# A change to a kernel

A Trainium2 kernel in raw Bass for eight cores. Each change is traced through the code before it is run; then its result is given, and at the end why.

## The inputs

From the reference program:

~~~python
kernel_name = 'mk_recurrent_d1_jaxref_r8_6a5a20'
~~~

The reference program's inputs, by name, type and shape, before any split over the cores:

~~~text
L0_attn_hidden_states: float32 [4, 1024, 256]
L0_attn_Wq: float32 [256, 2048]
L0_attn_bq: float32 [2048]
L0_attn_Wcmp: float32 [256, 1]
L0_attn_bcmp: float32 [1]
L0_attn_Wk: float32 [256, 128]
L0_attn_bk: float32 [128]
L0_attn_Wv: float32 [256, 128]
L0_attn_bv: float32 [128]
L0_attn_Wlk: float32 [256, 2048]
L0_attn_blk: float32 [2048]
L0_attn_Wlv: float32 [256, 2048]
L0_attn_blv: float32 [2048]
L0_attn_qn_w: float32 [128]
L0_attn_kn_w: float32 [128]
L0_attn_Wo: float32 [2048, 256]
L0_attn_bo: float32 [256]
L0_ffn_W1: float32 [1024, 256]
L0_ffn_W2: float32 [256, 1024]
L0_ffn_W3: float32 [1024, 256]
~~~

## The kernel

This version passes the check below. Parts that the changes do not touch are left out, as marked.

~~~python
from contextlib import ExitStack
import concourse.bass as bass
from concourse import mybir
F32, F16, BF16 = mybir.dt.float32, mybir.dt.float16, mybir.dt.bfloat16
ALU, ACT, AX = mybir.AluOpType, mybir.ActivationFunctionType, mybir.AxisListType
B, S, HID, NH, D, FF = 4, 1024, 256, 16, 128, 1024
CORES = 8
PARTS = CORES // B
P = 128
RATIO, TOPK = 4, 8
HALF = D // 4
ROT = 2 * HALF
KC = HID // P
# ... lines 14 to 25 left out
CHUNKS = tuple(-(-n // P) for n in SEEN)
MS = [sum(SEEN[i] - CUT[i] for i in range(t)) for t in range(QT + 1)]
FC = FF // P
W = 512
TILES = NH * QT
# ... lines 31 to 34 left out
LAG_EXP, LAG_SEL, LAG_SCALE, LAG_TURN, LAG_PV = 1, 2, 3, 4, 5
# ... lines 36 to 38 left out
FWHT_SCALE = float(FF) ** -0.5
# ... lines 40 to 46 left out
    return out, at
SM, SM_COLS = layout((("kw", D), ("qw", D), ("kws", ROT), ("qws", ROT), ("wcmp", HID), ("bcmp", 1), ("bk", D),
                      ("wkv", KC * 2 * D), ("bv", D), ("bo", HID), ("bvt", NH), ("qwt", 1), ("kwt", 1)))
CS, CS_COLS = layout((("ident", P), ("keep", P), ("next", P), ("group", CT), ("had", P), ("natural", C // P * C)))
BF, BF_COLS = layout((("ident", P), ("mask_l", 2 * 2 * P), ("mask_s", MS[QT])))
ET = C // P
TAB_K, TAB_E, TAB_Q = 0, KT, KT + ET
TAB = KT + ET + QT
def chain():
    out = []
    for q in range(QUADS):
        g, t = divmod(q, QT)
        if t == 0:
            out += [(KEY, g, 0, QT * q - 5), (KEY, g, 1, QT * q - 4)]
        else:
            out += [(KEY, g, t + 1, QT * q - 4)]
        out += [(QRY, g, t, QT * q - 2)]
    return out
CHAIN = chain()
UNIT = {c[0:3]: n for n, c in enumerate(CHAIN)}
AHEAD = {"project": 5, "square": 4, "rotate": 4, "sum": 3, "factor": 2, "scale": 1, "turn": 0}
VSTEP = (2, 3, 6, 10, 14)
SPLIT_HI = {(0, 0): -12, (0, 1): -11, (1, 0): -14, (1, 1): -13, (2, 0): -6, (2, 1): -5}
START, LAST = -1, TILES + LAG_PV + 1
PROJ, TURN, VAL, HAD, FFU, DOWN, WOUT = range(7)
# ... lines 72 to 80 stand in the diff
WARM = 22
def timetable():
    jobs = {m: [] for m in range(START, LAST)}
    for n, (_, _, _, ready) in enumerate(CHAIN):
        for kind, m in ((TURN, ready), (PROJ, ready - AHEAD["project"])):
            if m >= 0:
                jobs[m].append((kind, n))
    for g in range(NG):
        for j in range(KT):
            jobs[g * QT * HG + VSTEP[j]].append((VAL, g * KT + j))
    for m in jobs:
        jobs[m].sort(key=lambda j: (j[0] != TURN, j[0], j[1]))
# ... lines 93 to 104 stand in the diff
    ctx = ExitStack()
    with ctx:
        def sb(name, shape, dt):
            return ctx.enter_context(nc.sbuf_tensor(name, shape, dt))
        def bank(name):
            return ctx.enter_context(nc.psum_tensor(name, [P, W], F32))
        def sem(name):
            return ctx.enter_context(nc.semaphore(name))
        w2f = sb("w2f", [P, FC, HID], F32)
        wof = sb("wof", [P, NH, HID], F32)
        stg = [sb("stage0", [P, KC * FF], F32), sb("stage1", [P, KC * FF], F32)]
        w1f, w3f = (stg[n][:, :].rearrange("p (k f) -> p k f", k=KC) for n in range(2))
        xio = stg[0][:, 0:QT * HID].rearrange("p (t h) -> p t h", t=QT)
        f_z = stg[0][:, QT * HID:2 * QT * HID].rearrange("p (t h) -> p t h", t=QT)
        gate = stg[1][:, 0:QT * HID].rearrange("p (t h) -> p t h", t=QT)
        sums = sb("sums", [P, QT, HID], F32)
        sml = sb("sml", [P, SM_COLS], F32)
        cs = sb("cs", [P, CS_COLS], F32)
        mask_words = sb("mask_words", [P, BF_COLS // 2], F32)
        identb, mask_l, mask_s = (mask_words[:, :].bitcast(BF16)[:, a:b] for a, b in BF.values())
        mask_l = mask_l.rearrange("p (n k) -> p n k", n=2)
        ones_f = sb("ones_f", [P, P], F32)
        eps_c = sb("eps_c", [P, 3], F32)
        tabc, tabs = sb("tabc", [P, TAB, ROT], F32), sb("tabs", [P, TAB, ROT], F32)
        plain_w = sb("plain_w", [P, 1], F32)
# ... lines 130 to 152 left out
        also, _ = layout((("tables", (KT + ET + QT) * 3 * HALF), ("y", C), ("sq", C), ("t1", ET * ROT), ("t2", ET * ROT), ("r", ET),
                          ("s", ET)))
# ... lines 155 to 178 left out
        hid = sb("hid", [P, HALVES * FC, HW], F32)
        c_cv = hid[:, HALVES * FC - 1, :].rearrange(by_tile, e=ET)
        f_th = sb("f_th", [P, 2, HW], F32)
        f_a, f_g = sb("f_a", [P, HID], F32), sb("f_g", [P, HID], F32)
        def par(name, rows=slice(0, P)):
            a, b = SM[name]
            return sml[rows, a:b]
        def cst(name, rows=slice(0, P)):
            a, b = CS[name]
            return cs[rows, a:b]
        ident, keep, following = cst("ident"), cst("keep"), cst("next")
        natural = cst("natural").rearrange("p (e c) -> p e c", e=ET)
        wkv = par("wkv").rearrange("p (k d) -> p k d", k=KC)
        def over_heads(row, n=HG):
            return row.rearrange("p (o d) -> p o d", o=1).broadcast_to([P, n, row.shape[1]])
        def per_head(col, n=HG, width=D):
            return col.rearrange("p (h o) -> p h o", o=1).broadcast_to([P, n, width])
        J = [bank("proj0"), bank("proj1"), bank("proj2")]
        SC = [bank("score0"), bank("score1"), bank("score2")]
        T = bank("turn")
        X = bank("context")
        LG, WT = slice(0, RATIO * NT), slice(RATIO * NT, RATIO * NT + NT)
        late_in = sem("late_in")
        consts_in, small_in, tables_in, spread_in, masks_in = (
            sem("consts_in"), sem("small_in"), sem("tables_in"), sem("spread_in"), sem("masks_in"))
        x_in = [sem("x_in0"), sem("x_in1")]
# ... lines 205 to 211 stand in the diff
        bv_done = sem("bv_done")
        ln_stats, ln_aggr, ln_log, ln_rstd, xn_rows = (
            sem("ln_stats"), sem("ln_aggr"), sem("ln_log"), sem("ln_rstd"), sem("xn_rows"))
        xt_done, xth_done, xtl_done = sem("xt_done"), sem("xth_done"), sem("xtl_done")
        xqt_done, xqh_done, xqf_done, xql_done = sem("xqt_done"), sem("xqh_done"), sem("xqf_done"), sem("xql_done")
        lg_done, lt_done, c_step, lw_sub, lw_exp, lw_done, wt_done, bd_done, ent_done, ent_copied = (
            sem("lg_done"), sem("lt_done"), sem("c_step"), sem("lw_sub"), sem("lw_exp"), sem("lw_done"),
            sem("wt_done"), sem("bd_done"), sem("ent_done"), sem("ent_copied"))
        cv_rows, cv_turned, cv_done = sem("cv_rows"), sem("cv_turned"), sem("cv_done")
        ckv_done, ck_sq, ck_log, ck_rstd, ck_step, ck_turned, ckh_done, comp_done = (
            sem("ckv_done"), sem("ck_sq"), sem("ck_log"), sem("ck_rstd"), sem("ck_step"), sem("ck_turned"),
            sem("ckh_done"), sem("comp_done"))
        w_hi = [sem("wq_hi"), sem("wk_hi"), sem("wv_hi")]
        w_lo = [sem("wq_lo"), sem("wk_lo"), sem("wv_lo")]
        proj_done, biased, squared, summed = sem("proj_done"), sem("biased"), sem("squared"), sem("summed")
        fac_log, fac_done, q_negated = sem("fac_log"), sem("fac_done"), sem("q_negated")
        rot_parts, rotated, k_scaled = sem("rot_parts"), sem("rotated"), sem("k_scaled")
        hi_done, lo_done, v_done = sem("hi_done"), sem("lo_done"), sem("v_done")
        scores_done, top8_done, locmax_done, max_done, exp_done = (
            sem("scores_done"), sem("top8_done"), sem("locmax_done"), sem("max_done"),
            sem("exp_done"))
        sum_sel, den_done, sel_done, p_ready, turned, pt_ready, pv_done, ctx_done = (
            sem("sum_sel"), sem("den_done"), sem("sel_done"), sem("p_ready"), sem("turned"), sem("pt_ready"),
            sem("pv_done"), sem("ctx_done"))
        th_done, gate_done, hid_done = sem("th_done"), sem("gate_done"), sem("hid_done")
        fth_done, y_done, s_done, z_done, base_done, tile_done = (
            sem("fth_done"), sem("y_done"), sem("s_done"), sem("z_done"), sem("base_done"), sem("tile_done"))
        psc_ready, logistic_step = sem("psc_ready"), sem("logistic_step")
        def bank_of(kind, n):
            return J[PLACE[kind, n] % len(J)]
        def sparse_cols(t):
            return SEEN[t]
        def split_tile(m):
            q, h = divmod(m, HG)
            return (q, *divmod(q, QT), h)
        def keys_before(g, j):
            return ((g - 1) * QT + min(j, QT - 1)) * HG + HG
        def k_count(g, j):
            return g * KT + j + 1
        ROWS = ((KS0, NT), (0, KS0))
        GROUPS = ((3, 4, 5, 6, 7), (0, 1, 2))
        QUERY_BANK = (SC[2], X)
        def key_rows_bank(n):
            return (T[:, 0:KC * P].rearrange("p (k r) -> p k r", k=KC), slice(0, KC), slice(W, KVR)) if n == KC else \
                (SC[n][:, :], n, slice(0, W))
        CONTEXT_AFTER = {q * HG + HG - 1: q for q in range(QUADS)}
        paced = {nc.vector.engine: sem("dve_paced"), nc.gpsimd.engine: sem("pool_paced")}
        def by_itself(eng):
            eng.sem_inc(paced[eng.engine], 1)
        block = ctx.enter_context(nc.Block())
        @block.sync
        def _(sp):
            def load_rows(n):
                a, b = ROWS[n]
                sp.dma_start(xrow[:, a:b, :],
                             x[a * P:b * P, :].rearrange("(t p) h -> p t h", p=P)).then_inc(x_in[n], 16)
            def load_weights(g, a):
                if g:
                    sp.wait_ge(w_lo[a], KC * g)
                sp.dma_start(wst[:, a, :, :].rearrange("p k d -> p (k d)"),
                             wqkv[g * P:g * P + P, a * KC * W:(a + 1) * KC * W]).then_inc(w_in[a], 16)
            def load_bias(g, a):
# ... lines 274 to 279 stand in the diff
            load_weights(0, 1)
            load_rows(1)
# ... lines 282 to 295 stand in the diff
            sp.wait_ge(ckv_done, 1)
            sp.dma_start(wof[:, :, :].rearrange("p h d -> p (h d)"), wo).then_inc(wo_in, 16)
            load_weights(1, 2)
            for g in range(1, NG):
                load_bias(g, 1)
                if g + 1 < NG:
                    load_weights(g + 1, 1)
                load_bias(g, 0)
                if g == 2:
                    sp.wait_ge(proj_done, PLACE[FFU, HALVES * FC - 1] + 1)
                    sp.dma_start(stg[0][:, :], w2t).then_inc(w2_in, 16)
                if g + 1 < NG:
                    load_weights(g + 1, 0)
                    load_weights(g + 1, 2)
            sp.wait_ge(had_step, 6)
            sp.dma_start(xio[:, :, :], xown.rearrange("(t p) h -> p t h", p=P)).then_inc(xr_in, 16)
            for t in range(QT):
                sp.wait_ge(tile_done, t + 1)
                sp.dma_start(out[t * P:t * P + P, :], xio[:, t, :]).then_inc(o_out, 16)
            sp.wait_ge(o_out, 16 * QT)
        @block.gpsimd
        def _(pool):
            def weights_low(g, a, k):
                pool.wait_ge(w_hi[a], g * KC + k + 1)
                pool.tensor_tensor(wcl[:, g % 2, a, k, :], wst[:, a, k, :], wch[:, g % 2, a, k, :],
                                   ALU.subtract).then_inc(w_lo[a], 1)
            def rotate(n):
# ... lines 323 to 330 left out
                pool.tensor_tensor(rot1[:, :, :], of[:, :, 0:ROT], over_heads(tabc[:, tab, :]),
                                   ALU.mult).then_inc(rot_parts, 1)
                halves = of[:, :, 0:ROT].rearrange("p h (a d) -> p h a d", a=2)
                turned_tab = tabs[:, tab:tab + 1, :].rearrange("p o (a d) -> p o a d", a=2)
                pool.tensor_tensor(rot2[:, :, :, :], halves[:, :, ::-1, :], turned_tab.broadcast_to([P, HG, 2, HALF]),
                                   ALU.mult).then_inc(rot_parts, 1)
# ... lines 337 to 340 left out
            def k_scale(n):
                pool.wait_ge(fac_done, n + 1)
                pool.wait_ge(rotated, n + 1)
                to = y[:, n % YB, :, :]
                pool.tensor_tensor(to, to, per_head(rk[:, n % FB, :]), ALU.mult).then_inc(k_scaled, 1)
            def scale(m):
# ... lines 347 to 352 left out
                pool.tensor_scalar(prob[:, h, C:W], prob[:, h, C:W], rden[:, h, 1:2], 1.0,
                                   ALU.mult, ALU.mult).then_inc(p_ready, 1)
            def base(t):
# ... lines 356 to 358 left out
                pool.tensor_tensor(sums[:, t, :], sums[:, t, :], gate[:, t, :], ALU.mult).then_inc(z_done, 1)
                pool.wait_ge(z_done, t + 1)
                pool.tensor_tensor(xio[:, t, :], xio[:, t, :], sums[:, t, :], ALU.add).then_inc(base_done, 1)
            def hadamard_stage(n, minus):
                src, dst = stg[n % 2], stg[1 - n % 2]
                r = (1 << n) * HID
                a = src[:, :].rearrange("p (g two r) -> p g two r", two=2, r=r)
# ... lines 366 to 371 left out
                    pool.tensor_tensor(o[:, :, 1, :], a[:, :, 0, :], a[:, :, 1, :], ALU.subtract).then_inc(had_step, 1)
                else:
                    pool.tensor_tensor(o[:, :, 0, :], a[:, :, 0, :], a[:, :, 1, :], ALU.add).then_inc(had_step, 1)
            def rope_tables(first, of, count, w, ws, done):
                at = slice(first, first + count)
                four = [P, count, 2, HALF]
                flat = "p t a d -> p t (a d)"
                def by_row(name):
                    return par(name)[:, 0:ROT].rearrange("p (o a d) -> p o a d", o=1, a=2).broadcast_to(four)
                cos = angles[:, of:of + count, 0:1, :].broadcast_to(four)
                pool.tensor_tensor(tabc[:, at, 0:ROT].rearrange("p t (a d) -> p t a d", a=2), cos, by_row(w),
                                   ALU.mult).then_inc(done, 1)
                pool.tensor_tensor(tabs[:, at, :].rearrange("p t (a d) -> p t a d", a=2), angles[:, of:of + count, 1:3, :],
                                   by_row(ws), ALU.mult).then_inc(done, 1)
            pool.memset(eps_c[:, 0:1], LN_EPS)
            pool.memset(eps_c[:, 1:2], RMS_EPS)
            pool.memset(eps_c[:, 2:3], RMS_EPS * D).then_inc(set_done, 1)
            pool.memset(ones_f[:, :], 1.0).then_inc(set_done, 1)
            pool.memset(plain_w[0:ROT, :], 1.0).then_inc(plain_one, 1)
            pool.memset(prob[:, :, :], 0.0).then_inc(set_done, 1)
            for k in range(KC):
                weights_low(0, 1, k)
            pool.wait_ge(tables_in, 16)
            pool.wait_ge(small_in, 16)
            rope_tables(TAB_K, 0, KT + ET, "kw", "kws", tabk_ready)
# ... lines 397 to 405 stand in the diff
            k_scale(3)
            rotate(4)
            for k in range(KC):
                weights_low(0, 2, k)
            for m in range(LAST):
                if 0 <= m - LAG_SCALE < TILES:
                    scale(m - LAG_SCALE)
                for n in units_at("scale", m):
                    if CHAIN[n][0] == KEY:
                        k_scale(n)
                for n in units_at("rotate", m):
                    rotate(n)
                for (a, k), at in SPLIT_HI.items():
                    for g in range(NG):
                        if g and m == g * QT * HG + at + 1:
                            weights_low(g, a, k)
                if m in BUTTERFLY_STEPS:
                    hadamard_stage(*divmod(BUTTERFLY_STEPS.index(m), 2))
                if m in BASE_STEPS:
                    base(BASE_STEPS.index(m))
        @block.scalar
        def _(act):
            def weights_high(g, a, k):
                act.wait_ge(w_in[a], 16 * (g + 1))
                if g >= 2:
                    last = PLACE[VAL, (g - 1) * KT - 1] if a == 2 else PLACE[PROJ, UNIT[(QRY, KEY)[a], g - 2, (QT - 1, KT - 1)[a]]]
# ... lines 432 to 439 left out
            def v_rows(n):
                act.wait_ge(proj_done, PLACE[VAL, n] + 1)
                g, j = divmod(n, KT)
# ... lines 443 to 446 left out
            def factors(n):
                kind, g, t, _ = CHAIN[n]
                act.wait_ge(summed, n + 1)
                if kind == QRY:
                    at = (g * QT + t) % QB
                    first, to = nrq[:, at, :], rq[:, at, :]
                    act.activation(first, ss[:, n % FB, :], ACT.Ln, bias=eps_c[:, 2:3]).then_inc(fac_log, 1)
                else:
                    first = to = rk[:, n % FB, :]
                    act.activation(first, ss[:, n % FB, :], ACT.Ln, bias=eps_c[:, 1:2], scale=1.0 / D).then_inc(fac_log, 1)
                act.wait_ge(fac_log, n + 1)
                act.activation(to, first, EXP, scale=-0.5).then_inc(fac_done, 1)
            def q_negate(n):
                _, g, t, _ = CHAIN[n]
                at = (g * QT + t) % QB
                act.wait_ge(fac_done, n + 1)
                act.activation(nrq[:, at, :], rq[:, at, :], ACT.Copy, scale=-1.0).then_inc(q_negated, 1)
            def high(n):
                kind, g, j, _ = CHAIN[n]
                act.wait_ge(proj_done, PLACE[TURN, n] + 1)
# ... lines 467 to 475 left out
                of = bank_of(TURN, n)[:, :].rearrange("p (h d) -> p h d", h=HG)
# ... lines 477 to 507 left out
            def hidden_gate(n):
                place = PLACE[FFU, n]
                act.wait_ge(proj_done, place + 1)
                if n >= 2:
                    act.wait_ge(gate_done, n - 1)
                logistic(f_th[:, n % 2, :], bank_of(FFU, n)[:, 0:HW], 1.0, th_done)
# ... lines 514 to 519 left out
            def turned_rows(m):
# ... lines 521 to 524 left out
                cols = (CHUNKS[split_tile(m)[2]] + 2) * P
                act.activation(pt[:, i, 0:cols], T[:, 0:cols], ACT.Copy).then_inc(pt_ready, 1)
# ... lines 527 to 532 left out
            def rows_high(n):
                of, k, cols = key_rows_bank(n)
                act.wait_ge(xt_done, n + 1)
                act.activation(xnh[:, k, cols], of, ACT.Copy).then_inc(xth_done, 1)
# ... lines 537 to 542 left out
            def block_exp():
                act.wait_ge(lw_sub, 1)
                act.activation(c_lw[:, :, :], c_lw[:, :, :], EXP).then_inc(lw_exp, 1)
# ... lines 546 to 552 left out
            def compressed_norms():
                act.wait_ge(ck_step, 2)
                act.activation(c_r[:, :], c_s[:, :], ACT.Ln, bias=eps_c[:, 1:2], scale=1.0 / D).then_inc(ck_log, 1)
                act.wait_ge(ck_log, 1)
                act.activation(c_r[:, :], c_r[:, :], EXP, scale=-0.5).then_inc(ck_rstd, 1)
            def compressed_high():
                act.wait_ge(ck_turned, 1)
                act.activation(ckh[:, :], T[:, 0:C], ACT.Copy).then_inc(ckh_done, 1)
            def compressed_values():
                act.wait_ge(cv_turned, 1)
                act.activation(cvf[:, :, :], X[:, 0:C].rearrange("p (e d) -> p e d", e=ET),
                               ACT.Copy).then_inc(cv_done, 1)
            def plain_weights():
                rows = slice(ROT, D)
                act.activation(plain_w[rows, :], par("qwt", rows), ACT.Copy, scale=par("kwt", rows)).then_inc(plain_done, 1)
            act.wait_ge(set_done, 2)
            act.preload_act_table_set(LOG_EXP)
            norm_factors(0)
            for k in range(KC):
                weights_high(0, 1, k)
            for n in range(KC + 1):
                rows_high(n)
            norm_factors(1)
            for k in range(KC):
                queries_high(k)
# ... lines 578 to 613 stand in the diff
                    scale(m - LAG_SCALE)
                if 0 <= m - LAG_EXP < TILES:
                    exps(m - LAG_EXP)
                for n in units_at("factor", m):
                    factors(n)
                for (a, k), at in SPLIT_HI.items():
                    for g in range(NG):
                        if g and m == g * QT * HG + at:
                            weights_high(g, a, k)
                for kind, n in JOBS[m]:
                    if kind == VAL:
                        v_rows(n)
                    elif kind == TURN:
                        high(n)
                    elif kind in (HAD, FFU, DOWN):
                        {HAD: hadamard_rows, FFU: hidden_gate, DOWN: output_gate}[kind](n)
                for n in units_at("square", m):
                    squares(n)
                for n in units_at("factor", m):
                    if CHAIN[n][0] == QRY:
                        q_negate(n)
                if 0 <= m - LAG_TURN < TILES:
                    turned_rows(m - LAG_TURN)
        @block.vector
        def _(dve):
            def add_bias(n):
                kind, g, j, _ = CHAIN[n]
                a = int(kind == KEY)
                dve.wait_ge(b_in[a], 16 * (g + 1))
                dve.wait_ge(proj_done, PLACE[PROJ, n] + 1)
                if n >= YB:
                    dve.wait_ge(proj_done, PLACE[TURN, n - YB] + 1)
                dve.tensor_tensor(y[:, n % YB, :, :].rearrange("p h d -> p (h d)"), bank_of(PROJ, n)[:, :],
                                  qkb_in[:, a, :], ALU.add).then_inc(biased, 1)
# ... lines 648 to 650 left out
            def low(n):
# ... lines 652 to 658 left out
                of = bank_of(TURN, n)[:, :].rearrange("p (h d) -> p h d", h=HG)
                if kind == QRY:
# ... lines 661 to 663 left out
                    dve.scalar_tensor_tensor(l, of, plain_w[:, 0:1], h, ALU.mult, ALU.subtract).then_inc(lo_done, 1)
# ... lines 665 to 691 left out
            def shift(m):
                (q, _, _, h), i = split_tile(m), m % 2
                dve.wait_ge(locmax_done, m + 1)
                dve.tensor_scalar(nm[:, i, :], st[:, i, 0:9:8], 0.1 * NEG, nrq[:, q % QB, h:h + 1], ALU.max,
                                  ALU.mult).then_inc(max_done, 1)
            def select(m):
# ... lines 698 to 700 left out
                dve.scalar_tensor_tensor(prob[:, h, 0:ns], marked[:, i, 0:ns], 0.5 * PICKED, SC[m % 3][:, 0:ns],
                                         ALU.is_ge, ALU.mult, accum_out=den[:, i, 0:1]).then_inc(sum_sel, 1)
            def guard(m):
                i = m % 2
                dve.wait_ge(sum_sel, m + 1)
                dve.tensor_scalar(den[:, i, :], den[:, i, :], DEN_MIN, 2.0, ALU.max, ALU.mult).then_inc(den_done, 1)
            def factors(m):
                dve.wait_ge(den_done, m + 1)
                dve.reciprocal(rden[:, m % HG, :], den[:, m % 2, :]).then_inc(sel_done, 1)
# ... lines 710 to 717 left out
            def normalise_rows(n):
                dve.wait_ge(ln_rstd, n + 1)
                for t in GROUPS[n]:
                    dve.tensor_scalar(xrow[:, t, :], xrow[:, t, :], lnm[:, t, 0:1], lnr[:, t:t + 1], ALU.subtract,
                                      ALU.mult).then_inc(xn_rows, 1)
            def rows_low(n):
                of, k, cols = key_rows_bank(n)
                dve.wait_ge(xth_done, n + 1)
                dve.tensor_tensor(xnl[:, k, cols], of, xnh[:, k, cols], ALU.subtract).then_inc(xtl_done, 1)
# ... lines 727 to 729 left out
            def row_logits(first, last):
                dve.wait_ge(small_in, 16)
                dve.wait_ge(xn_rows, last)
                for n in range(first, last):
# ... lines 734 to 736 left out
                    dve.tensor_tensor_reduce(c_dot[:, n % 2, :], xrow[:, t, :], par("wcmp"), 1.0, 0.0, ALU.mult, ALU.add,
# ... lines 738 to 741 left out
            def logits_less_maxima():
                dve.wait_ge(lt_done, 1)
                dve.tensor_scalar(c_lw[:, :, :].rearrange("c r t -> c (r t)"), X[0:CT, LG], par("bcmp", slice(0, CT)),
# ... lines 745 to 750 left out
            def block_weights():
# ... lines 752 to 756 left out
                dve.tensor_tensor(c_lw[:, :, :], c_lw[:, :, :], over_block(c_gr[:, :]), ALU.mult).then_inc(lw_done, 1)
            def block_diagonal():
                dve.wait_ge(wt_done, 1)
                dve.tensor_tensor(c_bd[:, :, :], X[:, WT].rearrange("p (t o) -> p t o", o=1).broadcast_to([P, NT, CT]),
                                  cst("group").rearrange("p (o c) -> p o c", o=1).broadcast_to([P, NT, CT]),
                                  ALU.mult).then_inc(bd_done, 1)
            ends = slice(KVR, TAB)
# ... lines 764 to 769 left out
                dve.tensor_tensor(c_cv[:, :, :], rows[:, :, D:2 * D], over_heads(par("bv"), ET),
                                  ALU.add).then_inc(cv_rows, 1)
            def rotate_entries():
                dve.wait_ge(ck_sq, 1)
                dve.tensor_reduce(c_s[:, :], c_sq[:, :, :], AX.X, ALU.add).then_inc(ck_step, 1)
                dve.wait_ge(tabk_ready, 2)
                dve.tensor_tensor(c_t1[:, :, :], c_y[:, :, 0:ROT], tabc[:, TAB_E:TAB_E + ET, :],
                                  ALU.mult).then_inc(ck_step, 1)
                pairs = "p e (a d) -> p e a d"
                halves = c_y[:, :, 0:ROT].rearrange(pairs, a=2)
                dve.tensor_tensor(c_t2[:, :, :].rearrange(pairs, a=2), halves[:, :, ::-1, :],
                                  tabs[:, TAB_E:TAB_E + ET, :].rearrange(pairs, a=2), ALU.mult).then_inc(ck_step, 1)
                dve.wait_ge(ck_step, 4)
                dve.tensor_tensor(c_y[:, :, 0:ROT], c_t1[:, :, :], c_t2[:, :, :], ALU.add).then_inc(ck_step, 1)
                dve.wait_ge(ck_rstd, 1)
                dve.wait_ge(ck_step, 5)
                dve.tensor_tensor(c_y[:, :, :], c_y[:, :, :], per_head(c_r[:, :], ET), ALU.mult).then_inc(ck_step, 1)
            def compressed_low():
                dve.wait_ge(ckh_done, 1)
                dve.tensor_tensor(ckl[:, :], T[:, 0:C], ckh[:, :], ALU.subtract).then_inc(comp_done, 1)
            def hidden(n):
                bank_ = bank_of(FFU, n)
                dve.wait_ge(th_done, n + 1)
                if n:
# ... lines 794 to 800 stand in the diff
                                         ALU.mult).then_inc(y_done, 1)
            def attention_sum(n):
                g, t = divmod(n, QT)
                dve.wait_ge(proj_done, PLACE[WOUT, n] + 1)
                if g:
                    dve.wait_ge(s_done, n - QT + 1)
                before = sums[:, t, :] if g else par("bo")
                dve.tensor_tensor(sums[:, t, :], bank_of(WOUT, n)[:, 0:HID], before, ALU.add).then_inc(s_done, 1)
            def last_share(t):
                n = (NG - 1) * QT + t
                dve.wait_ge(proj_done, PLACE[WOUT, n] + 1)
                dve.wait_ge(y_done, t + 1)
                dve.tensor_tensor(f_z[:, t, :], bank_of(WOUT, n)[:, 0:HID], gate[:, t, :], ALU.mult).then_inc(s_done, 1)
            def result(t):
                dve.wait_ge(s_done, (NG - 1) * QT + t + 1)
                dve.wait_ge(base_done, t + 1)
                dve.tensor_tensor(xio[:, t, :], f_z[:, t, :], xio[:, t, :], ALU.add).then_inc(tile_done, 1)
            row_statistics(0)
            normalise_rows(0)
            row_statistics(1)
            for n in range(KC + 1):
                rows_low(n)
            normalise_rows(1)
            row_logits(0, 4)
            queries_low(0)
            add_bias(0)
            queries_low(1)
            row_logits(4, 5)
# ... lines 829 to 853 stand in the diff
                if sel:
                    select(m - LAG_SEL)
                if new:
                    top8(m)
                if sel:
                    guard(m - LAG_SEL)
                if new:
                    mark(m)
                if sel:
                    factors(m - LAG_SEL)
                if new:
                    shift(m)
                if m == 0:
                    sum_squares(4)
                    add_bias(5)
                for kind, n in JOBS[m]:
                    if kind == PROJ:
                        add_bias(n)
                    elif kind == TURN:
                        low(n)
                    elif kind in (FFU, DOWN):
                        {FFU: hidden, DOWN: gating}[kind](n)
                    elif kind == WOUT:
                        if n < (NG - 1) * QT:
                            attention_sum(n)
# ... lines 879 to 886 left out
        def _(pe):
            def split_product(out_, lhs, rhs, start, stop):
                pairs = ((lhs[0], rhs[0]), (lhs[0], rhs[1]), (lhs[1], rhs[0]))
                for n, (l, r) in enumerate(pairs):
                    ins = pe.matmul(out_, l, r, start=start and n == 0, stop=stop and n == 2)
                return ins
            def project(n):
                kind, g, j, _ = CHAIN[n]
                bank_ = turn_of(PROJ, n)
                a, xh, xl = (1, xnh, xnl) if kind == KEY else (0, xqh, xql)
                if g == 0:
                    if kind == QRY:
                        pe.wait_ge(xql_done, KC)
                    else:
                        pe.wait_ge(xtl_done, KC + 1)
                pe.wait_ge(w_lo[a], KC * (g + 1))
                rows = slice(j * P, j * P + P)
                for k in range(KC):
                    ins = split_product(bank_[:, :], (xh[:, k, rows], xl[:, k, rows]),
                                        (wch[:, g % 2, a, k, :], wcl[:, g % 2, a, k, :]), k == 0, k == KC - 1)
                ins.then_inc(proj_done, 1)
            def project_values(n):
                g, j = divmod(n, KT)
                bank_ = turn_of(VAL, n)
                pe.wait_ge(w_lo[2], KC * (g + 1))
                rows = slice(j * P, j * P + P)
                for k in range(KC):
                    ins = split_product(bank_[:, :], (xnh[:, k, rows], xnl[:, k, rows]),
                                        (wch[:, g % 2, 2, k, :], wcl[:, g % 2, 2, k, :]), k == 0, k == KC - 1)
                ins.then_inc(proj_done, 1)
            def turn_heads(n):
                kind, g, j, _ = CHAIN[n]
                bank_ = turn_of(TURN, n)
                if kind == KEY:
                    pe.wait_ge(k_scaled, k_count(g, j))
                else:
                    pe.wait_ge(rotated, n + 1)
                for h in range(HG):
                    ins = pe.matmul(bank_[:, h * P:h * P + P], y[:, n % YB, h, :], ident, start=(h == 0),
                                    stop=(h == HG - 1), is_transpose=True)
                ins.then_inc(proj_done, 1)
            def scores(m):
# ... lines 929 to 938 left out
                keys = slice(t * P, t * P + 2 * P)
                split_product(to[:, C:W], qs, (kh[:, h, keys], kl[:, h, keys]), True, True).then_inc(scores_done, 1)
            def turn(m):
# ... lines 942 to 947 left out
                for n, b in enumerate(blocks):
# ... lines 949 to 951 left out
            def values(m):
# ... lines 953 to 960 left out
                jobs = [cvf[:, n, :] for n in range(CHUNKS[t])] + [vf[:, t, h, :], vf[:, t + 1, h, :]]
                for n, v in enumerate(jobs):
                    cols = slice(n * P, n * P + P)
                    ins = pe.matmul(X[:, h * P:h * P + P], v, pt[:, i, cols], start=(n == 0),
                                    stop=(n == len(jobs) - 1))
# ... lines 966 to 1011 left out
                                        start=(k == 0), stop=(k == KC - 1))
                ins.then_inc(ckv_done, 1)
            def turn_compressed():
                pe.wait_ge(ck_step, 6)
                for e in range(ET):
                    ins = pe.matmul(T[:, 0:C], c_y[:, e, :], natural[:, e, :], start=(e == 0), stop=(e == ET - 1))
                ins.then_inc(ck_turned, 1)
            def order_values():
                pe.wait_ge(cv_rows, 1)
                for to in range(ET):
                    for e in range(ET):
                        ins = pe.matmul(X[:, to * P:to * P + P], natural[:, e, to * P:to * P + P], c_cv[:, e, :],
                                        start=(e == 0), stop=(e == ET - 1))
                ins.then_inc(cv_turned, 1)
            def turn_of(kind, n):
                place = PLACE[kind, n]
                if place >= len(J):
                    before, k = ORDER[place - len(J)]
                    done = {PROJ: biased, TURN: lo_done, VAL: v_done, HAD: had_done, FFU: hid_done, DOWN: y_done,
                            WOUT: s_done}[before]
                    pe.wait_ge(done, k + 1)
                return J[place % len(J)]
            def hadamard(n):
                bank_ = turn_of(HAD, n)
                pe.wait_ge(had_step, 6)
# ... lines 1037 to 1046 stand in the diff
                rows = slice(half * HW, half * HW + HW)
                for i, w in enumerate((w1f, w3f)):
                    for k in range(KC):
                        ins = pe.matmul(bank_[:, i * HW:i * HW + HW], w[:, k, hcol], xqf[:, k, rows], start=(k == 0),
                                        stop=(k == KC - 1))
                ins.then_inc(proj_done, 1)
# ... lines 1053 to 1059 stand in the diff
                ins.then_inc(proj_done, 1)
            def attention_out(q):
                bank_ = turn_of(WOUT, q)
                pe.wait_ge(ctx_done, q + 1)
                if q == 0:
                    pe.wait_ge(wo_in, 16)
                for h in range(HG):
                    ins = pe.matmul(bank_[:, 0:HID], ctx_f[:, q % 2, h, :], wof[:, q // QT * HG + h, :], start=(h == 0),
                                    stop=(h == HG - 1))
                ins.then_inc(proj_done, 1)
            def keep_warm(n, where):
                for _ in range(n):
                    pe.matmul(where[:, 0:P], ones_f[:, :], ones_f[:, :], start=True, stop=True)
            pe.wait_ge(set_done, 2)
            keep_warm(WARM, J[2])
# ... lines 1075 to 1102 stand in the diff
            project(4)
            project(5)
            for m in range(LAST):
                for kind, n in JOBS[m]:
                    {PROJ: project, TURN: turn_heads, VAL: project_values, HAD: hadamard, FFU: up, DOWN: down,
                     WOUT: attention_out}[kind](n)
                if 0 <= m - LAG_PV < TILES:
                    values(m - LAG_PV)
                if 0 <= m - LAG_TURN < TILES:
                    turn(m - LAG_TURN)
                if 0 <= m + 1 < TILES:
                    scores(m + 1)
def shape_constants(part):
    import numpy as np
    f4 = np.float32
    token = np.arange(S).reshape(NT, P)
    keys, mine = token[list(ORDER_OF[part][KS0:])].reshape(-1), token[list(QUERY_OF[part])].reshape(-1)
    inv = f4(1) / (10000.0 ** (np.arange(HALF) * (2.0 / ROT))).astype(f4)
    order = token[list(ORDER_OF[part])].reshape(-1)[RATIO - 1::RATIO]
    where = np.concatenate([keys, order, mine]).astype(f4)
    ang = (where[:, None] * inv[None, :]).astype(f4).astype(np.float64)
    cos, sin = np.cos(ang), np.sin(ang)
    tables = np.stack([cos, -sin, sin], 1).astype(f4).reshape(TAB, P, 3 * HALF).transpose(1, 0, 2).reshape(P, -1)
    tables = np.ascontiguousarray(tables)
# ... lines 1127 to 1156 left out
def kernel(**inputs):
# ... lines 1158 to 1172 left out
    shared = {
# ... lines 1174 to 1176 left out
        "w1t": rows(np.ascontiguousarray(g["L0_ffn_W1"].T)),
        "w3t": rows(np.ascontiguousarray(g["L0_ffn_W3"].T)),
# ... lines 1179 to 1181 left out
    hidden = a("hidden_states")
    maps = []
    for core in range(CORES):
        b, part = divmod(core, PARTS)
        consts, spread, tables, masks = shape_constants(part)
        by_tile = hidden[b].reshape(NT, P, HID)
# ... lines 1188 to 1196 left out
    for core in range(CORES):
        b, part = divmod(core, PARTS)
        whole[b, list(QUERY_OF[part])] = r.results[core]["out"].reshape(QT, P, HID)
    return whole.reshape(B, S, HID)
~~~

## The check

Each version is built for the chip and then run in the instruction-level simulator with its race detector on. The run must end, and the outputs must be finite and agree with the reference within bounds. A version can fail by a data race, a semaphore race, a deadlock, NaN or inf, wrong values, a read of memory that it has not written, or a refusal by the build. The simulator fills memory that was never written with NaN and refuses most reads of bytes that still belong to an earlier tile.

## Change 1, to the kernel above

~~~diff
--- before.py
+++ after.py
@@ -72,9 +72,9 @@
 HALVES = 2
 HW = OWN // HALVES
 HT = HW // P
-FILL = 5
+FILL = 7
 STEPS = {HAD: (38, 39, 40, 41), DOWN: (50, 54, 57, 60),
-         FFU: (START,) * FILL + (1, 3, 5, 7, 9, 11, 13, 15, 17, 19, 21),
+         FFU: (START,) * FILL + (5, 7, 9, 11, 13, 15, 17, 19, 21),
          WOUT: tuple(QT * q + 10 for q in range(QUADS - 1)) + (LAST - 1,)}
 BUTTERFLY_STEPS = (25, 27, 29, 31, 33, 35)
 BASE_STEPS = (56, 57, 61, 64)
@@ -93,12 +93,15 @@
     for kind, steps in STEPS.items():
         for n, m in enumerate(steps):
             jobs[m].append((kind, n))
-    jobs[START] = [(PROJ, 0), (PROJ, 1), (FFU, 0), (FFU, 1), (FFU, 2), (TURN, 0), (TURN, 1), (PROJ, 2), (FFU, 3),
-                   (FFU, 4), (TURN, 2), (PROJ, 3), (PROJ, 4), (PROJ, 5)]
+    jobs[START] = [(PROJ, 0), (PROJ, 1), (FFU, 0), (FFU, 1), (FFU, 2), (FFU, 3), (FFU, 4), (TURN, 0), (TURN, 1),
+                   (PROJ, 2), (FFU, 5), (PROJ, 3), (FFU, 6), (TURN, 2), (PROJ, 4), (PROJ, 5)]
     return jobs
 JOBS = timetable()
 ORDER = [j for m in sorted(JOBS) for j in JOBS[m]]
 PLACE = {j: n for n, j in enumerate(ORDER)}
+def up_of(n):
+    side, r = divmod(n, HALVES * FC // 2)
+    return r // (FC // 2), side * (FC // 2) + r % (FC // 2)
 def units_at(task, m):
     return [n for n, c in enumerate(CHAIN) if c[3] - AHEAD[task] == m]
 def program(nc, x, xown, wqkv, qkb, wo, w1t, w3t, w2t, small, consts, spread, tables, masks, out):
@@ -205,7 +208,7 @@
         w_in = [sem("wq_in"), sem("wk_in"), sem("wv_in")]
         b_in = [sem("bq_in"), sem("bk_in")]
         w2_in, wo_in, xr_in, o_out = sem("w2_in"), sem("wo_in"), sem("xr_in"), sem("o_out")
-        stage_in = [sem("stage_in%d" % i) for i in range(2)]
+        stage_in = [sem("stage_in%d" % i) for i in range(4)]
         set_done, tabk_ready, tabq_ready = sem("set_done"), sem("tabk_ready"), sem("tabq_ready")
         had_step, had_done = sem("had_step"), sem("had_done")
         plain_one, plain_done = sem("plain_one"), sem("plain_done")
@@ -274,6 +277,11 @@
                 if g:
                     sp.wait_ge(biased, UNIT[(QRY, KEY)[a], g - 1, (QT - 1, KT - 1)[a]] + 1)
                 sp.dma_start(qkb_in[:, a, :], qkb[g * P:g * P + P, a * W:a * W + W]).then_inc(b_in[a], 16)
+            def load_up(side):
+                cols = slice(side * FF // 2, (side + 1) * FF // 2)
+                for n, src in enumerate((w1t, w3t)):
+                    sp.dma_start((w1f, w3f)[n][:, :, cols],
+                                 src.rearrange("p (k f) -> p k f", k=KC)[:, :, cols]).then_inc(stage_in[2 * side + n], 16)
             late, had = SM["wkv"][0], CS["had"][0]
             load_rows(0)
             sp.dma_start(cs[:, 0:had], consts[:, 0:had]).then_inc(consts_in, 16)
@@ -282,14 +290,14 @@
             sp.dma_start(sml[:, 0:late], small[:, 0:late]).then_inc(small_in, 16)
             load_bias(0, 1)
             sp.dma_start(scrap("tables"), tables).then_inc(tables_in, 16)
-            for n, src in enumerate((w1t, w3t)):
-                sp.dma_start(stg[n][:, :], src).then_inc(stage_in[n], 16)
+            load_up(0)
+            load_weights(0, 0)
             sp.dma_start(c_spread, spread).then_inc(spread_in, 16)
-            load_weights(0, 0)
             load_bias(0, 0)
             sp.dma_start(sml[:, late:SM_COLS], small[:, late:SM_COLS]).then_inc(late_in, 16)
             sp.dma_start(cs[:, had:CS_COLS], consts[:, had:CS_COLS]).then_inc(late_in, 16)
             sp.dma_start(mask_words[:, :], masks).then_inc(masks_in, 16)
+            load_up(1)
             load_weights(0, 2)
             load_weights(1, 1)
             load_weights(1, 0)
@@ -397,9 +405,9 @@
             rotate(0)
             rotate(1)
             k_scale(0)
-            k_scale(1)
             for k in range(KC):
                 weights_low(0, 0, k)
+            k_scale(1)
             rope_tables(TAB_Q, TAB_Q, QT, "qw", "qws", tabq_ready)
             rotate(2)
             rotate(3)
@@ -578,36 +586,38 @@
                 queries_full(k)
             squares(0)
             squares(1)
+            hidden_gate(0)
             factors(0)
-            block_exp()
             for k in range(KC):
                 weights_high(0, 0, k)
-            hidden_gate(0)
+            hidden_gate(1)
             factors(1)
-            hidden_gate(1)
+            block_exp()
             hidden_gate(2)
             act.wait_ge(late_in, 32)
             act.activation(bvh[:, :], par("bvt"), ACT.Copy, scale=0.5).then_inc(bv_done, 1)
             plain_weights()
+            hidden_gate(3)
+            hidden_gate(4)
             copy_entries()
             high(0)
             high(1)
             squares(2)
             compressed_squares()
-            hidden_gate(3)
             compressed_norms()
-            factors(2)
-            q_negate(2)
-            hidden_gate(4)
+            hidden_gate(5)
             compressed_high()
-            compressed_values()
             act.wait_ge(plain_one, 1)
             act.wait_ge(plain_done, 1)
             high(2)
+            compressed_values()
             squares(3)
+            factors(2)
+            q_negate(2)
+            hidden_gate(6)
+            factors(3)
             for k in range(KC):
                 weights_high(0, 2, k)
-            factors(3)
             squares(4)
             for m in range(LAST):
                 if 0 <= m - LAG_SCALE < TILES:
@@ -794,7 +804,8 @@
                     dve.wait_ge(hid_done, n)
                 dve.tensor_tensor(f_a[:, :], f_th[:, n % 2, :], bank_[:, 0:HW], ALU.mult).then_inc(gate_done, 1)
                 dve.wait_ge(gate_done, n + 1)
-                dve.tensor_tensor(hid[:, n, :], f_a[:, :], bank_[:, HW:2 * HW], ALU.mult).then_inc(hid_done, 1)
+                half, j = up_of(n)
+                dve.tensor_tensor(hid[:, half * FC + j, :], f_a[:, :], bank_[:, HW:2 * HW], ALU.mult).then_inc(hid_done, 1)
             def gating(t):
                 dve.wait_ge(fth_done, t + 1)
                 dve.scalar_tensor_tensor(gate[:, t, :], bank_of(DOWN, t)[:, 0:HID], FWHT_SCALE, f_g[:, :], ALU.mult,
@@ -829,25 +840,27 @@
             add_bias(1)
             row_logits(5, NT)
             sum_squares(0)
+            hidden(0)
             logits_less_maxima()
             sum_squares(1)
             block_weights()
-            hidden(0)
+            hidden(1)
             block_diagonal()
-            hidden(1)
             hidden(2)
+            hidden(3)
+            hidden(4)
             low(0)
             low(1)
             add_bias(2)
             compressed_rows()
-            hidden(3)
             rotate_entries()
+            hidden(5)
+            add_bias(3)
             sum_squares(2)
-            hidden(4)
             compressed_low()
             low(2)
-            add_bias(3)
             sum_squares(3)
+            hidden(6)
             add_bias(4)
             for m in range(LAST):
                 sel, new = 0 <= m - LAG_SEL < TILES, 0 <= m < TILES
@@ -1037,10 +1050,10 @@
                 pe.matmul(bank_[:, :], cst("had"), stg[1][:, n * W:n * W + W], start=True,
                           stop=True).then_inc(proj_done, 1)
             def up(n):
-                half, j = divmod(n, FC)
+                half, j = up_of(n)
                 bank_ = turn_of(FFU, n)
-                if n == 0:
-                    for staged in stage_in:
+                if j % (FC // 2) == 0 and half == 0:
+                    for staged in stage_in[2 * j // (FC // 2):2 * j // (FC // 2) + 2]:
                         pe.wait_ge(staged, 16)
                     pe.wait_ge(xqf_done, KC)
                 hcol = slice(j * P, j * P + P)
@@ -1053,7 +1066,7 @@
             def down(t):
                 bank_ = turn_of(DOWN, t)
                 rows = slice(t % HT * P, t % HT * P + P)
-                pe.wait_ge(hid_done, (t // HT + 1) * FC)
+                pe.wait_ge(hid_done, HALVES * FC)
                 pe.wait_ge(had_done, KC * FF // W)
                 for j in range(FC):
                     ins = pe.matmul(bank_[:, 0:HID], hid[:, t // HT * FC + j, rows], w2f[:, j, :], start=(j == 0), stop=(j == FC - 1))
@@ -1075,28 +1088,28 @@
             pe.wait_ge(consts_in, 16)
             key_rows()
             query_rows()
-            keep_warm(6, J[2])
             pe.wait_ge(set_done, 3)
             project(0)
             project(1)
-            keep_warm(8, J[2])
             up(0)
+            up(1)
             turn_logits()
-            up(1)
+            up(2)
+            up(3)
             weights_by_row()
-            up(2)
+            up(4)
             entries(range(0, NT // 2))
             entries(range(NT // 2, NT))
             turn_heads(0)
             turn_heads(1)
             project(2)
             compressed_rows()
-            up(3)
-            up(4)
+            up(5)
+            project(3)
+            up(6)
             turn_compressed()
+            turn_heads(2)
             order_values()
-            turn_heads(2)
-            project(3)
             pe.wait_ge(comp_done, 1)
             pe.wait_ge(masks_in, 16)
             scores(0)
~~~

### Trace

1. The diff, in order.
 - `FILL` 5 to 7, with FFU steps now 5..21.
 - `jobs[START]` reordered.
 - `up_of` added.
 - `stage_in` grows from 2 to 4.
 - `load_up(side)` loads column halves of `w1f`/`w3f`. `load_weights(0, 0)` moves earlier and `load_up(1)` comes after the masks.
 - Pool: `k_scale(1)` goes behind `weights_low(0, 0, k)`.
 - ACT and DVE prologues reordered with `hidden_gate`/`hidden` 5 and 6 added.
 - `hidden` writes `hid[:, half * FC + j, :]`.
 - `up` uses `up_of` and waits by side. `down` waits for `HALVES * FC`.
 - PE prologue reordered, with two `keep_warm` calls removed.

2. Timetable. The FFU tuple has 7 START entries plus 9 steps (5, 7, ..., 21), 16 in all, equal to `HALVES * FC`. The old one had 5 + 11 = 16. Jobs 7 to 15 keep their old steps; only 5 and 6 leave steps 1 and 3. `jobs[START]` holds 16 jobs: P0 P1 F0 F1 F2 F3 F4 T0 T1 P2 F5 P3 F6 T2 P4 P5. The PE text issues project 0, 1, up 0, 1, 2, 3, 4, turn_heads 0, 1, project 2, up 5, project 3, up 6, turn_heads 2, project 4, 5. The two agree, so each `PLACE + 1` names the right increment of `proj_done`.

3. `up_of`. n=0..3 give half 0, j 0..3; n=4..7 give half 1, j 0..3; n=8..11 give half 0, j 4..7; n=15 gives (1, 7). Slots are 0-3, 8-11, 4-7, 12-15, each once. Does `down` read a slot too early? `down(0)` reads 0..7, complete only after n=11; its wait is now `hid_done >= 16`, met by n=15 at step 21, while DOWN starts at 50. `hidden` chains on `hid_done >= n`, so the count is faithful.

4. Staging. `load_up(0)` writes columns 0..511 and increments stage_in[0] and [1]; `load_up(1)` writes 512..1023 and increments [2] and [3]. In `up`, n=0 has j=0, half=0 and takes slice [0:2]. n=4 has half 1 and no wait, but it reads j=0 already covered on the same queue. n=8 has j=4, half 0: `2 * 4 // 4` = 2, slice [2:4]. Reads for j 0..3 stop at column 511, disjoint from the second pair of DMAs. Each semaphore has a single DMA and full 16. The later `w2t` DMA into `stg[0]` still waits for `PLACE[FFU, 15] + 1`, behind the n=8 waits. `xqf_done` is met before n=0.

5. Banks and `turn_of`. Places map modulo 3. Place 3 (F1, J0) waits biased 1; 4 (F2) biased 2; 5 (F3, J2) hid_done 1; 6 (F4) hid_done 2; 7 (T0) hid_done 3; 8 (T1) hid_done 4; 9 (P2) hid_done 5; 10 (F5) lo_done 1; 11 (P3) lo_done 2; 12 (F6) biased 3; 13 (T2) hid_done 6; 14 (P4) biased 4; 15 (P5) hid_done 7. The removed `keep_warm` calls only wrote J2 and carried no wait. `ones_f` is still used by the first warm-up, behind `set_done >= 2`.

6. Deadlock, first part. Can PE at up(3) get hid_done 1? DVE reaches `hidden(0)` after `sum_squares(0)`; ACT gives th_done 1 right after `squares(1)`, needing biased 2, already issued. `turn_logits` needs the row logits, so `logits_less_maxima` proceeds. ACT: factors(0), weights_high(0,0), hidden_gate(1) on up(1), factors(1) on sum_squares(1), which DVE runs before `block_weights`. Then `block_exp` gives lw_exp, DVE finishes `block_weights`, and PE runs `weights_by_row`. up(4) needs hid_done 2, from `hidden(1)`, placed before `block_diagonal`. No cycle.

7. Second part. DVE `block_diagonal` frees the entries; hidden 2, 3, 4 need th_done 3..5. ACT emits hidden_gate 2, 3, 4 before `copy_entries`, with gate_done 1, 2, 3, all obtainable. T0 needs k_scaled 1, T1 needs k_scaled 2. Pool's `weights_low(0, 0, k)` before `k_scale(1)` needs weights_high(0,0), which ACT runs before factors(1) on a DMA with no wait. P2 then finds hid_done 5 and w_lo[0].

8. Third part. DVE low 0, 1, add_bias 2, compressed_rows need ACT high 0, 1 and PE's compressed product, issued after P2. ACT squares(2) needs biased 3. compressed_norms needs `c_s`, from rotate_entries, while rotate_entries needs ck_rstd: both come before hidden(5) and hidden_gate(5). PE F5, P3, F6 need lo_done 1, 2 and biased 3, then turn_compressed needs ck_step 6. ACT compressed_high follows. DVE hidden(5), add_bias(3), sum_squares(2), compressed_low follow. T2 needs hid_done 6 and rotated 3. high(2) waits for T2 and low(2) follows. compressed_values needs order_values, now right after T2. factors(2) needs summed 3, already emitted. hidden_gate(6), then DVE hidden(6) after sum_squares(3), needing squares(3), which ACT has issued. factors(3) gets summed 4. The order is acyclic in the printed lines.

9. Does high(2) need the `rq` of factors(2), now made later? `low` for a query uses `plain_w`; `nrq` enters in `shift`. Some lines of `high` are left out, but the printed use places the factor after the scores. ACT still waits for plain_one and plain_done ahead of high(2).

10. Does squares(3), now ahead of factors(2), overwrite squares still being summed? Its own waits are left out. squares(1) already precedes factors(0), so there must be two slots or an own wait; with two slots, slot 1 was released by summed 2, awaited in factors(1) before it.

11. Aliases. hid[8] is now written by n=4 before `compressed_rows`. `c_cv` is hid[15], written only by n=15 as formerly. Where the scrap of tables, y, sq lies is in left-out lines. Its total is about 1056+256+256+128+128+4 = 1828 floats, which fits `w2f` (2048), whereas adding `c_cv` (256) gives 2084 and does not; this suits c_cv having been put in `hid` on its own. Nothing printed places scrap in slots 8 to 11.

12. PSUM X: order_values now follows T2, and `compressed_values` reads X before ACT's loop; `values(0)` comes after pt_ready, a later ACT instruction on a strict FIFO queue, per the Trainium skill's PSUM page. T is written by turn_compressed and read by compressed_high and compressed_low; `comp_done` guards the later turns.

13. Two more semaphores leave the total near 105, below the 256 on the core, of which some are reserved. No buffer grows. The strided DMA slices are plain copies with contiguous 512-float runs.

14. Weighing. The riskiest new access is the early write of hid[8..11], with `down` reading across halves; `pe.wait_ge(hid_done, HALVES * FC)` closes the read side, while the scrap placement stays unseen but points elsewhere. Every ring wait and prologue dependency resolves. The forecast is a pass.

Verdict before the run: it passes the check (chance of passing: 84 in 100).

### Result

The version passed the check. It also gave the right result on a Trainium2 chip.

## Why change 1 passed

A near version failed with a semaphore race:

~~~text
SemaphoreRace: PE (I-3622) waits for semaphore $117 stage_in0 >= 16, which can be met by SP (I-59) (incremented it to 16) and also by SP (I-67) (incremented it to 32): on hardware the wait may pass after either.
~~~

From that version to this one:

~~~diff
--- before.py
+++ after.py
@@ -209,5 +209,5 @@
         b_in = [sem("bq_in"), sem("bk_in")]
         w2_in, wo_in, xr_in, o_out = sem("w2_in"), sem("wo_in"), sem("xr_in"), sem("o_out")
-        stage_in = [sem("stage_in%d" % i) for i in range(2)]
+        stage_in = [sem("stage_in%d" % i) for i in range(4)]
         set_done, tabk_ready, tabq_ready = sem("set_done"), sem("tabk_ready"), sem("tabq_ready")
         had_step, had_done = sem("had_step"), sem("had_done")
@@ -282,5 +282,5 @@
                 for n, src in enumerate((w1t, w3t)):
                     sp.dma_start((w1f, w3f)[n][:, :, cols],
-                                 src.rearrange("p (k f) -> p k f", k=KC)[:, :, cols]).then_inc(stage_in[n], 16)
+                                 src.rearrange("p (k f) -> p k f", k=KC)[:, :, cols]).then_inc(stage_in[2 * side + n], 16)
             late, had = SM["wkv"][0], CS["had"][0]
             load_rows(0)
@@ -1054,6 +1054,6 @@
                 bank_ = turn_of(FFU, n)
                 if j % (FC // 2) == 0 and half == 0:
-                    for staged in stage_in:
-                        pe.wait_ge(staged, 16 * (j // (FC // 2) + 1))
+                    for staged in stage_in[2 * j // (FC // 2):2 * j // (FC // 2) + 2]:
+                        pe.wait_ge(staged, 16)
                     pe.wait_ge(xqf_done, KC)
                 hcol = slice(j * P, j * P + P)
~~~

The place most easily broken is the split of the `w1f`/`w3f` load into two halves. `load_up(0)` brings columns 0 to 511 and `load_up(1)` columns 512 to 1023, and no wait stands between them on the `sp` queue. `up(0)` must know that the first half has landed.

In the near version both halves added 16 to the same `stage_in[n]`, and `up` waited for `16 * (j // (FC // 2) + 1)`, which is 16 at j = 0. The message says that the wait for `stage_in0 >= 16` can be met by I-59 (to 16) and by I-67 (to 32). In the near version's printed lines only the `w1t` loads of sides 0 and 1 add to `stage_in[0]`, and only `up(0)` waits for it at 16, so these are the two DMAs and the wait that the message names. The rule comes from the message. The Trainium skill's DMA page gives its ground: with two DMAs in flight on one semaphore, early engine completions of the later can fill the earlier one's count.

Here `.then_inc(stage_in[2 * side + n], 16)` gives each of the four DMAs its own semaphore. `up` waits for [0:2] at n = 0 and for [2:4] at n = 8, where `2 * 4 // 4` is 2. `up_of` gives n = 0 to 7 only j = 0 to 3, so no earlier unit reads past column 511. Units 4 and 12 have no wait of their own and follow these on PE's queue.

The trace in hindsight. Step 4 decided it: "Each semaphore has a single DMA and full 16" is exactly what the near version lacked, and its slices and columns recount correctly. Step 14 ranked another access as the riskiest.

Step 11 is false in "written only by n=15": `c_cv` is a view of hid[15], and `dve.tensor_tensor(c_cv[:, :, :], ...` writes there too.

Steps 6 to 8 leaned on unprinted waits, for instance in `turn_logits`, step 9 on the left-out lines of `high`, step 10 on a guess about slots, and step 11 on a guess about where the scrap lies. The simulator's pass settles, for its own checks, that no deadlock or race lay there, and the chip gave the right result too.

To carry over. When one load is split into two DMAs that may be in flight together, check that a wait meant for the first half uses a semaphore that the second does not increment, and that no consumer before the second wait reads the second half's columns.
